# A raw Bass DLRM tower: indirect gathers plus one-hot lookups of seven small tables, pairwise dot products in PSUM, and a three-layer MLP with hand-written semaphores

A Trainium2 kernel in raw Bass, reviewed for correctness before it was run.

## The reference

~~~python
import numpy as np
import jax
import jax.numpy as jnp
def _softmax(x, axis=-1):
    return jax.nn.softmax(x, axis=axis)
def _gelu(x):
    return jax.nn.gelu(x, approximate=True)
def _silu(x):
    return jax.nn.silu(x)
def _sigmoid(x):
    return jax.nn.sigmoid(x)
def _layernorm(x, axis=-1, eps=1e-05):
    m = jnp.mean(x, axis=axis, keepdims=True)
    v = jnp.var(x, axis=axis, keepdims=True)
    return (x - m) / jnp.sqrt(v + eps)
def _scatter_add(tgt, idx, src, axis=0):
    return tgt.at[idx].add(src)
def _segment_sum(src, seg, n):
    return jax.ops.segment_sum(src, seg, n)
kernel_name = 'mk_dlrm_tower_d1_rec_r8_4ba464'
def setup_inputs(seed: int=0):
    np.random.seed(seed)
    _w = jnp.asarray
    def _rec_inputs():
        import jax
        import jax.numpy as jnp
        _tk = jax.random.key(seed)
        ids = jnp.stack([jax.random.randint(jax.random.fold_in(_tk, 200 + f), (512,), 0, v, jnp.int32) for f, v in enumerate([125000, 1000, 1250, 1250, 1250, 1000, 1250, 1000, 1250, 1000, 12500, 12500, 1000, 12500, 1250, 1250, 12500, 12500, 1000, 1250, 12500, 1250, 12500, 12500, 1000, 1000])], axis=1)
        tbl_0 = 0.05 * jax.random.normal(jax.random.fold_in(_tk, 500 + 0), (125000, 128), jnp.float32)
        tbl_1 = 0.05 * jax.random.normal(jax.random.fold_in(_tk, 500 + 1), (1000, 128), jnp.float32)
        tbl_2 = 0.05 * jax.random.normal(jax.random.fold_in(_tk, 500 + 2), (1250, 128), jnp.float32)
        tbl_3 = 0.05 * jax.random.normal(jax.random.fold_in(_tk, 500 + 3), (1250, 128), jnp.float32)
        tbl_4 = 0.05 * jax.random.normal(jax.random.fold_in(_tk, 500 + 4), (1250, 128), jnp.float32)
        tbl_5 = 0.05 * jax.random.normal(jax.random.fold_in(_tk, 500 + 5), (1000, 128), jnp.float32)
        tbl_6 = 0.05 * jax.random.normal(jax.random.fold_in(_tk, 500 + 6), (1250, 128), jnp.float32)
        tbl_7 = 0.05 * jax.random.normal(jax.random.fold_in(_tk, 500 + 7), (1000, 128), jnp.float32)
        tbl_8 = 0.05 * jax.random.normal(jax.random.fold_in(_tk, 500 + 8), (1250, 128), jnp.float32)
        tbl_9 = 0.05 * jax.random.normal(jax.random.fold_in(_tk, 500 + 9), (1000, 128), jnp.float32)
        tbl_10 = 0.05 * jax.random.normal(jax.random.fold_in(_tk, 500 + 10), (12500, 128), jnp.float32)
        tbl_11 = 0.05 * jax.random.normal(jax.random.fold_in(_tk, 500 + 11), (12500, 128), jnp.float32)
        tbl_12 = 0.05 * jax.random.normal(jax.random.fold_in(_tk, 500 + 12), (1000, 128), jnp.float32)
        tbl_13 = 0.05 * jax.random.normal(jax.random.fold_in(_tk, 500 + 13), (12500, 128), jnp.float32)
        tbl_14 = 0.05 * jax.random.normal(jax.random.fold_in(_tk, 500 + 14), (1250, 128), jnp.float32)
        tbl_15 = 0.05 * jax.random.normal(jax.random.fold_in(_tk, 500 + 15), (1250, 128), jnp.float32)
        tbl_16 = 0.05 * jax.random.normal(jax.random.fold_in(_tk, 500 + 16), (12500, 128), jnp.float32)
        tbl_17 = 0.05 * jax.random.normal(jax.random.fold_in(_tk, 500 + 17), (12500, 128), jnp.float32)
        tbl_18 = 0.05 * jax.random.normal(jax.random.fold_in(_tk, 500 + 18), (1000, 128), jnp.float32)
        tbl_19 = 0.05 * jax.random.normal(jax.random.fold_in(_tk, 500 + 19), (1250, 128), jnp.float32)
        tbl_20 = 0.05 * jax.random.normal(jax.random.fold_in(_tk, 500 + 20), (12500, 128), jnp.float32)
        tbl_21 = 0.05 * jax.random.normal(jax.random.fold_in(_tk, 500 + 21), (1250, 128), jnp.float32)
        tbl_22 = 0.05 * jax.random.normal(jax.random.fold_in(_tk, 500 + 22), (12500, 128), jnp.float32)
        tbl_23 = 0.05 * jax.random.normal(jax.random.fold_in(_tk, 500 + 23), (12500, 128), jnp.float32)
        tbl_24 = 0.05 * jax.random.normal(jax.random.fold_in(_tk, 500 + 24), (1000, 128), jnp.float32)
        tbl_25 = 0.05 * jax.random.normal(jax.random.fold_in(_tk, 500 + 25), (1000, 128), jnp.float32)
        _rk = jax.random.fold_in(_tk, 7)
        r_dense_x = -0.000514642 + 1.00011 * jax.random.normal(jax.random.fold_in(_rk, 101), (512, 128), jnp.float32)
        W_top1 = 0.0456912 * jax.random.normal(jax.random.fold_in(_tk, 801), (479, 512), jnp.float32)
        W_top2 = 0.0441942 * jax.random.normal(jax.random.fold_in(_tk, 802), (512, 256), jnp.float32)
        W_top3 = 0.0625 * jax.random.normal(jax.random.fold_in(_tk, 803), (256, 1), jnp.float32)
        b_top1 = jnp.zeros((512,), jnp.float32)
        b_top2 = jnp.zeros((256,), jnp.float32)
        return (r_dense_x, ids, tbl_0, tbl_1, tbl_2, tbl_3, tbl_4, tbl_5, tbl_6, tbl_7, tbl_8, tbl_9, tbl_10, tbl_11, tbl_12, tbl_13, tbl_14, tbl_15, tbl_16, tbl_17, tbl_18, tbl_19, tbl_20, tbl_21, tbl_22, tbl_23, tbl_24, tbl_25, W_top1, b_top1, W_top2, b_top2, W_top3)
    r_dense_x, ids, tbl_0, tbl_1, tbl_2, tbl_3, tbl_4, tbl_5, tbl_6, tbl_7, tbl_8, tbl_9, tbl_10, tbl_11, tbl_12, tbl_13, tbl_14, tbl_15, tbl_16, tbl_17, tbl_18, tbl_19, tbl_20, tbl_21, tbl_22, tbl_23, tbl_24, tbl_25, W_top1, b_top1, W_top2, b_top2, W_top3 = _rec_inputs()
    def _L0_rec_setup():
        import jax, jax.numpy as jnp
        import numpy as np
        F = 26
        D = 128
        B = 2048
        _TRIU_I, _TRIU_J = np.triu_indices(F + 1, k=1)
        _TRIU_I = jnp.asarray(_TRIU_I)
        _TRIU_J = jnp.asarray(_TRIU_J)
        key = jax.random.key(seed)
        k1, k2 = jax.random.split(key)
        sparse_x = jax.random.normal(k1, (B, F, D), dtype=jnp.float32)
        dense_x = jax.random.normal(k2, (B, D), dtype=jnp.float32)
        return {'sparse_x': sparse_x, 'dense_x': dense_x}
    _L0_rec_all = _L0_rec_setup()
    _L0_rec_in = {k: v for k, v in _L0_rec_all.items() if k in ()}
    del _L0_rec_all
    return {'r_dense_x': r_dense_x, 'ids': ids, 'tbl_0': tbl_0, 'tbl_1': tbl_1, 'tbl_2': tbl_2, 'tbl_3': tbl_3, 'tbl_4': tbl_4, 'tbl_5': tbl_5, 'tbl_6': tbl_6, 'tbl_7': tbl_7, 'tbl_8': tbl_8, 'tbl_9': tbl_9, 'tbl_10': tbl_10, 'tbl_11': tbl_11, 'tbl_12': tbl_12, 'tbl_13': tbl_13, 'tbl_14': tbl_14, 'tbl_15': tbl_15, 'tbl_16': tbl_16, 'tbl_17': tbl_17, 'tbl_18': tbl_18, 'tbl_19': tbl_19, 'tbl_20': tbl_20, 'tbl_21': tbl_21, 'tbl_22': tbl_22, 'tbl_23': tbl_23, 'tbl_24': tbl_24, 'tbl_25': tbl_25, 'W_top1': W_top1, 'b_top1': b_top1, 'W_top2': W_top2, 'b_top2': b_top2, 'W_top3': W_top3}
def reference(r_dense_x, ids, tbl_0, tbl_1, tbl_2, tbl_3, tbl_4, tbl_5, tbl_6, tbl_7, tbl_8, tbl_9, tbl_10, tbl_11, tbl_12, tbl_13, tbl_14, tbl_15, tbl_16, tbl_17, tbl_18, tbl_19, tbl_20, tbl_21, tbl_22, tbl_23, tbl_24, tbl_25, W_top1, b_top1, W_top2, b_top2, W_top3):
    import jax
    import jax.numpy as jnp
    def _L0_rec_ref(sparse_x, dense_x):
        import jax, jax.numpy as jnp
        import numpy as np
        F = 26
        D = 128
        B = 2048
        _TRIU_I, _TRIU_J = np.triu_indices(F + 1, k=1)
        _TRIU_I = jnp.asarray(_TRIU_I)
        _TRIU_J = jnp.asarray(_TRIU_J)
        combined = jnp.concatenate([sparse_x, dense_x[:, None, :]], axis=1)
        interact = jnp.einsum('bfd,bgd->bfg', combined, combined)
        return interact[:, _TRIU_I, _TRIU_J]
    e = jnp.stack([tbl_0[ids[:, 0]], tbl_1[ids[:, 1]], tbl_2[ids[:, 2]], tbl_3[ids[:, 3]], tbl_4[ids[:, 4]], tbl_5[ids[:, 5]], tbl_6[ids[:, 6]], tbl_7[ids[:, 7]], tbl_8[ids[:, 8]], tbl_9[ids[:, 9]], tbl_10[ids[:, 10]], tbl_11[ids[:, 11]], tbl_12[ids[:, 12]], tbl_13[ids[:, 13]], tbl_14[ids[:, 14]], tbl_15[ids[:, 15]], tbl_16[ids[:, 16]], tbl_17[ids[:, 17]], tbl_18[ids[:, 18]], tbl_19[ids[:, 19]], tbl_20[ids[:, 20]], tbl_21[ids[:, 21]], tbl_22[ids[:, 22]], tbl_23[ids[:, 23]], tbl_24[ids[:, 24]], tbl_25[ids[:, 25]]], axis=1)
    z = _L0_rec_ref(e, r_dense_x)
    z = z.reshape(z.shape[0], -1)
    h = jnp.concatenate([z, r_dense_x], axis=1)
    h = jnp.maximum(h @ W_top1 + b_top1, 0.0)
    h = jnp.maximum(h @ W_top2 + b_top2, 0.0)
    y = h @ W_top3
    return y
_drawn_inputs = setup_inputs
def setup_inputs(seed=0):
    import zlib
    import numpy as np
    out = dict(_drawn_inputs(seed))
    spreads = {'b_top1': (0.0, 0.1), 'b_top2': (0.0, 0.1)}
    factors = {}
    for name, (base, spread) in spreads.items():
        noise = np.random.default_rng([zlib.crc32(name.encode()), seed]).standard_normal(out[name].shape)
        drawn = base * np.exp(spread * noise) if base else spread * noise
        out[name] = jnp.asarray(drawn.astype(out[name].dtype))
    for name, factor in factors.items():
        out[name] = (out[name] * factor).astype(out[name].dtype)
    return out
~~~

## The kernel

A first version; none has passed the check yet.

The kernel looks up 26 embeddings per sample. Nineteen tables go through indirect DMA and a PE transpose, and seven 1000-row tables go through exact one-hot matmuls on a three-way bf16 split. Each group of four samples then gets one Gram matmul, whose useful blocks ScalarE and VectorE move into a `PAIRS` layout matching a host-permuted `W_top1`. The MLP for tile t-1 runs on TensorE under the pair moves of tile t, and the five engines are ordered only by explicit semaphores.

~~~python
from contextlib import ExitStack
import concourse.bass as bass
from concourse import mybir
F32 = mybir.dt.float32
F16 = mybir.dt.float16
BF16 = mybir.dt.bfloat16
U32 = mybir.dt.uint32
I32 = mybir.dt.int32
ALU = mybir.AluOpType
ACT = mybir.ActivationFunctionType
P = 128
BATCH = 512
D = 128
TILES = BATCH // P
NTAB = 26
NVEC = NTAB + 1
SLOTS = 32
PART_COLS = 7
QUAD = 4
NCOL = NVEC - 1
HALF = 64
H1, H2 = 512, 256
HC1, HC2 = H1 // P, H2 // P
BANK = 512
HOT = [1, 5, 7, 9, 12, 18, 24]
HOT_PARTS = 125
COLD = [f for f in range(NTAB) if f not in HOT]
GROUP = 4
SLOT_FIELD = [NTAB] + COLD + HOT
TURNED = 1 + len(COLD)
GROUPS = [list(range(a, min(a + GROUP, TURNED))) for a in range(0, TURNED, GROUP)]
NG = len(GROUPS)
PART_RANGE = [(1 + PART_COLS * s, min(NVEC, 1 + PART_COLS * (s + 1))) for s in range(4)]
def build(nc, x, ids, ids_t, tables, w1_pairs, w1_dense, b1, w2, b2, w3, out):
    hot_rows = [tables[f].shape[0] // HOT_PARTS for f in HOT]
    max_chunks = max(hot_rows)
    n_hot = len(HOT)
    with ExitStack() as ctx:
        def sb(name, shape, dt):
            return ctx.enter_context(nc.sbuf_tensor(name, shape, dt))
        def psum(name, shape, dt=F32):
            return ctx.enter_context(nc.psum_tensor(name, shape, dt))
        def sem(name):
            return ctx.enter_context(nc.semaphore(name))
        idx = sb("idx", [P, TILES, NTAB], U32)
        rows = sb("rows", [P, TILES, TURNED, D], F32)
        ident = sb("ident", [P, P], F32)
        XT = sb("XT", [P, BATCH, SLOTS], F32)
        denseT = sb("denseT", [P, BATCH], F32)
        PAIRS = sb("PAIRS", [P, PART_COLS, BATCH], F32)
        W1P = sb("W1P", [P, PART_COLS, H1], F32)
        W1D = sb("W1D", [P, H1], F32)
        W2 = sb("W2", [P, HC1, H2], F32)
        W3 = sb("W3", [P, HC2], F32)
        B1 = sb("B1", [P, HC1], F32)
        B2 = sb("B2", [P, HC2], F32)
        h1 = sb("h1", [P, 2, HC1, P], F32)
        h2 = sb("h2", [P, 2, HC2, P], F32)
        y = sb("y", [1, BATCH], F32)
        hot_tab = [sb(f"hot_tab{i}", [P, max_chunks * D], F32) for i in range(2)]
        hot_rest = [sb(f"hot_rest{i}", [P, max_chunks * D], F32) for i in range(2)]
        hot_low = [sb(f"hot_low{i}", [P, max_chunks * D], BF16) for i in range(2)]
        hot_ids = [sb(f"hot_ids{i}", [P, BATCH], I32) for i in range(2)]
        hot_idsf = sb("hot_idsf", [P, BATCH], F16)
        onehot = [sb(f"onehot{i}", [P, max_chunks, BATCH], BF16) for i in range(2)]
        row_no_i = {n: sb(f"row_no_i{n}", [P, n], I32) for n in sorted(set(hot_rows))}
        row_no = {n: sb(f"row_no{n}", [P, n], F32) for n in sorted(set(hot_rows))}
        turn_ps = [psum(f"turn_ps{i}", [P, BANK]) for i in range(2)]
        gram_ps = psum("gram_ps", [P, 4, BANK])
        h1_ps = psum("h1_ps", [P, HC1, P])
        h2_ps = psum("h2_ps", [P, BANK])
        idx_in = sem("idx_in")
        dense_in = sem("dense_in")
        w1_in = sem("w1_in")
        w2_in = sem("w2_in")
        bias_in = sem("bias_in")
        hot_in = [sem(f"hot_in{i}") for i in range(2)]
        gathered = [sem(f"gathered{g}") for g in range(NG)]
        ident_zero = sem("ident_zero")
        ident_ready = sem("ident_ready")
        iota_ready = sem("iota_ready")
        row_no_ready = sem("row_no_ready")
        cleared = sem("cleared")
        rest_ready = sem("rest_ready")
        low_ready = sem("low_ready")
        idsf_ready = sem("idsf_ready")
        onehot_ready = sem("onehot_ready")
        turned = sem("turned")
        turn_read = {"act": sem("turn_read_act"), "dve": sem("turn_read_dve")}
        gram_ready = sem("gram_ready")
        pairs_act = sem("pairs_act")
        pairs_dve = sem("pairs_dve")
        h1_sum = sem("h1_sum")
        h1_ready = sem("h1_ready")
        h2_sum = sem("h2_sum")
        h2_ready = sem("h2_ready")
        y_sum = sem("y_sum")
        y_ready = sem("y_ready")
        stored = sem("stored")
        block = ctx.enter_context(nc.Block())
        early = [("turn", 0, g) for g in range(NG)] + [("turn", 1, g) for g in range(NG)]
        fills = []
        for n in range(n_hot):
            fills.append(("hot", n))
            if n >= 1 and n - 1 < len(early):
                fills.append(early[n - 1])
        done_early = max(0, n_hot - 1)
        before_gram = [[] for _ in range(TILES)]
        before_gram[0] = early[done_early:NG]
        next_tile = [[] for _ in range(TILES)]
        next_tile[0] = early[max(done_early, NG):]
        for t in range(1, TILES - 1):
            next_tile[t] = [("turn", t + 1, g) for g in range(NG)]
        fills += before_gram[0]
        for t in range(TILES):
            fills += next_tile[t]
        fill_no = {item: i for i, item in enumerate(fills)}
        n_first = len(fills) - sum(len(later) for later in next_tile)
        reader = ["act"] * n_first + ["dve"] * (len(fills) - n_first)
        def wait_emptied(eng, upto):
            for who in ("act", "dve"):
                count = reader[:upto + 1].count(who)
                if count:
                    eng.wait_ge(turn_read[who], count)
        def fills_for_tile(t):
            return max(fill_no[i] for i in [("hot", n) for n in range(n_hot)] + [("turn", t, g) for g in range(NG)])
        def gather_count(g):
            return sum(1 for s in GROUPS[g] if s > 0)
        @block.sync
        def _(sp):
            sp.dma_start(idx[:], ids.bitcast(U32).rearrange("(t p) f -> p t f", p=P)).then_inc(idx_in, 16)
            def load_hot(n):
                if n >= 2:
                    sp.wait_ge(turned, fill_no[("hot", n - 2)] + 1)
                f, c = HOT[n], hot_rows[n]
                sp.dma_start(hot_tab[n % 2][0:HOT_PARTS, 0:c * D],
                             tables[f].rearrange("(p c) d -> p (c d)", c=c)).then_inc(hot_in[n % 2], 16)
                sp.dma_start(hot_ids[n % 2][:], ids_t[f:f + 1, :].broadcast_to([P, BATCH])).then_inc(hot_in[n % 2], 16)
            load_hot(0)
            load_hot(1)
            sp.dma_start(rows[:, :, 0, :], x.rearrange("(t p) d -> p t d", p=P)).then_inc(dense_in, 16)
            load_hot(2)
            sp.dma_start(W1P[:], w1_pairs).then_inc(w1_in, 16)
            sp.dma_start(W1D[:], w1_dense).then_inc(w1_in, 16)
            sp.dma_start(W2[:], w2.rearrange("(c p) n -> p c n", p=P)).then_inc(w2_in, 16)
            with nc.allow_non_contiguous_dma(reason="a few hundred words of biases and W_top3"):
                sp.dma_start(W3[:], w3.rearrange("(c p) n -> p (c n)", p=P)).then_inc(w2_in, 16)
                sp.dma_start(B1[:], b1.rearrange("(c p) -> p c", p=P)).then_inc(bias_in, 16)
                sp.dma_start(B2[:], b2.rearrange("(c p) -> p c", p=P)).then_inc(bias_in, 16)
            for n in range(3, n_hot):
                load_hot(n)
            sp.wait_ge(y_ready, TILES)
            sp.dma_start(out.rearrange("b o -> o b"), y[:]).then_inc(stored, 16)
            sp.wait_ge(stored, 16)
        @block.gpsimd
        def _(pool):
            pool.wait_ge(ident_zero, 1)
            pool.affine_select(out=ident[:], in_=ident[:], compare_op=ALU.not_equal, fill=1.0, base=0,
                               pattern=[[-1, P]], channel_multiplier=1).then_inc(ident_ready, 1)
            for n in sorted(row_no_i):
                pool.iota(row_no_i[n][:], pattern=[[1, n]], base=0, channel_multiplier=n).then_inc(iota_ready, 1)
            pool.wait_ge(idx_in, 16)
            for t in range(TILES):
                for g in range(NG):
                    if t:
                        pool.wait_ge(gathered[g], 16 * gather_count(g) * t)
                    for s in GROUPS[g]:
                        if s:
                            f = SLOT_FIELD[s]
                            pool.indirect_dma_start(
                                rows[:, t, s, :], None, tables[f],
                                bass.IndirectOffsetOnAxis(ap=idx[:, t, f:f + 1], axis=0)).then_inc(gathered[g], 16)
        def empty_bank(eng, copy, i):
            eng.wait_ge(turned, i + 1)
            ps = turn_ps[i % 2]
            item = fills[i]
            if item[0] == "hot":
                copy(XT[:, :, TURNED + item[1]], ps[:]).then_inc(turn_read[reader[i]], 1)
                return
            _, t, g = item
            s0, n = GROUPS[g][0], len(GROUPS[g])
            here = slice(t * P, (t + 1) * P)
            if s0 == 0:
                copy(denseT[:, here], ps[:, 0:P])
            copy(XT[:, here, s0:s0 + n].rearrange("d s f -> d f s"),
                 ps[:, 0:n * P].rearrange("d (f s) -> d f s", f=n)).then_inc(turn_read[reader[i]], 1)
        def move_pairs(eng, copy, t, half, quads, done):
            eng.wait_ge(gram_ready, 2 * t + half + 1)
            for j in quads:
                for s in range(4):
                    lo, hi = PART_RANGE[s]
                    src = gram_ps[32 * j:32 * j + 32, :, 0:QUAD * QUAD * NCOL] \
                        .rearrange("a k (q n) -> a k q n", q=QUAD)[:, :, :, j * NCOL + lo - 1:j * NCOL + hi - 1]
                    b0 = t * P + half * HALF
                    dst = PAIRS[32 * s:32 * s + 32, 0:hi - lo, b0:b0 + HALF] \
                        .rearrange("a n (k q j) -> a k q j n", q=QUAD, j=QUAD)[:, :, :, j, :]
                    last = copy(dst, src)
            last.then_inc(done, 1)
        @block.scalar
        def _(act):
            def copy(dst, src):
                return nc.scalar.copy(dst, src)
            def relu1(t, n):
                act.wait_ge(h1_sum, t + 1)
                nc.scalar.activation(h1[:, t % 2, n, :], h1_ps[:, n, :], ACT.Relu,
                                     bias=B1[:, n:n + 1]).then_inc(h1_ready, 1)
            def relu2(t):
                for n in range(HC2):
                    act.wait_ge(h2_sum, t + 1)
                    nc.scalar.activation(h2[:, t % 2, n, :], h2_ps[:, n * P:(n + 1) * P], ACT.Relu,
                                         bias=B2[:, n:n + 1]).then_inc(h2_ready, 1)
                act.wait_ge(y_sum, t + 1)
                copy(y[0:1, t * P:(t + 1) * P], h2_ps[0:1, H2:H2 + P]).then_inc(y_ready, 1)
            for i in range(n_first):
                empty_bank(act, copy, i)
            act.wait_ge(bias_in, 32)
            for t in range(TILES):
                move_pairs(act, copy, t, 0, (0, 1), pairs_act)
                if t:
                    for n in range(HC1):
                        relu1(t - 1, n)
                move_pairs(act, copy, t, 1, (0, 1), pairs_act)
                if t:
                    relu2(t - 1)
            for n in range(HC1):
                relu1(TILES - 1, n)
            relu2(TILES - 1)
        @block.vector
        def _(dve):
            def copy(dst, src):
                return nc.vector.tensor_copy(dst, src)
            nc.vector.memset(ident[:], 0.0).then_inc(ident_zero, 1)
            nc.vector.memset(XT[:, :, NVEC:SLOTS], 0.0).then_inc(cleared, 1)
            lo, hi = PART_RANGE[3]
            nc.vector.memset(PAIRS[96:128, hi - lo:PART_COLS, :], 0.0).then_inc(cleared, 1)
            for k, n in enumerate(sorted(row_no_i)):
                dve.wait_ge(iota_ready, k + 1)
                copy(row_no[n][:], row_no_i[n][:]).then_inc(row_no_ready, 1)
            dve.wait_ge(row_no_ready, len(row_no))
            for n in range(n_hot):
                b, c = n % 2, hot_rows[n]
                part = slice(0, HOT_PARTS)
                dve.wait_ge(hot_in[b], 32 * (n // 2 + 1))
                if n >= 2:
                    dve.wait_ge(turned, fill_no[("hot", n - 2)] + 1)
                if n >= 1:
                    dve.wait_ge(onehot_ready, sum(hot_rows[:n]))
                copy(hot_idsf[:], hot_ids[b][:]).then_inc(idsf_ready, 1)
                high = hot_tab[b][part, 0:c * D].bitcast(BF16)[:, 1::2]
                nc.vector.tensor_tensor(hot_rest[b][part, 0:c * D], hot_tab[b][part, 0:c * D], high,
                                        ALU.subtract).then_inc(rest_ready, 1)
                dve.wait_ge(idsf_ready, n + 1)
                for k in range(c):
                    nc.vector.tensor_scalar(onehot[b][part, k, :], hot_idsf[part, :], row_no[c][part, k:k + 1], None,
                                            ALU.is_equal).then_inc(onehot_ready, 1)
                dve.wait_ge(rest_ready, n + 1)
                mid = hot_rest[b][part, 0:c * D].bitcast(BF16)[:, 1::2]
                nc.vector.tensor_tensor(hot_low[b][part, 0:c * D], hot_rest[b][part, 0:c * D], mid,
                                        ALU.subtract).then_inc(low_ready, 1)
            for t in range(TILES):
                move_pairs(dve, copy, t, 0, (2, 3), pairs_dve)
                if t == 0:
                    for item in next_tile[0]:
                        empty_bank(dve, copy, fill_no[item])
                move_pairs(dve, copy, t, 1, (2, 3), pairs_dve)
                if t:
                    for item in next_tile[t]:
                        empty_bank(dve, copy, fill_no[item])
        @block.tensor
        def _(pe):
            pe.wait_ge(ident_ready, 1)
            def bank_free(i):
                if i >= 2:
                    wait_emptied(pe, i - 2)
            def fill(item):
                i = fill_no[item]
                ps = turn_ps[i % 2]
                bank_free(i)
                if item[0] == "hot":
                    n = item[1]
                    b, c = n % 2, hot_rows[n]
                    part = slice(0, HOT_PARTS)
                    words = [hot_tab[b][part, 0:c * D].bitcast(BF16), hot_rest[b][part, 0:c * D].bitcast(BF16)]
                    pe.wait_ge(rest_ready, n + 1)
                    for which in range(3):
                        if which == 2:
                            pe.wait_ge(low_ready, n + 1)
                        for k in range(c):
                            if which == 0:
                                pe.wait_ge(onehot_ready, sum(hot_rows[:n]) + k + 1)
                            if which < 2:
                                w = words[which][:, 2 * k * D + 1:2 * (k + 1) * D:2]
                            else:
                                w = hot_low[b][part, k * D:(k + 1) * D]
                            last = nc.tensor.matmul(ps[:], w, onehot[b][part, k, :],
                                                    start=(which == 0 and k == 0), stop=(which == 2 and k == c - 1))
                    last.then_inc(turned, 1)
                    return
                _, t, g = item
                if gather_count(g):
                    pe.wait_ge(gathered[g], 16 * gather_count(g) * (t + 1))
                if GROUPS[g][0] == 0:
                    pe.wait_ge(dense_in, 16)
                for k, s in enumerate(GROUPS[g]):
                    last = nc.tensor.transpose(ps[:, k * P:(k + 1) * P], rows[:, t, s, :], ident[:])
                last.then_inc(turned, 1)
            def gram(t, half):
                wait_emptied(pe, fills_for_tile(t))
                b = 2 * t + half
                if b:
                    pe.wait_ge(pairs_act, b)
                    pe.wait_ge(pairs_dve, b)
                for q in range(HALF // QUAD):
                    s0 = t * P + half * HALF + q * QUAD
                    four = XT[:, s0:s0 + QUAD, :]
                    o = (q % QUAD) * QUAD * NCOL
                    last = nc.tensor.matmul(gram_ps[:, q // QUAD, o:o + QUAD * NCOL],
                                            four.rearrange("d s f -> d (s f)"), four[:, :, 1:NVEC],
                                            start=True, stop=True)
                last.then_inc(gram_ready, 1)
            def layer1(t, s0, ns, final):
                here = slice(t * P + s0, t * P + s0 + ns)
                if t and s0 == 0:
                    pe.wait_ge(h1_ready, HC1 * t)
                for n in range(HC1):
                    hid = slice(n * P, (n + 1) * P)
                    o = h1_ps[:, n, s0:s0 + ns]
                    nc.tensor.matmul(o, W1D[:, hid], denseT[:, here], start=True, stop=False)
                    for k in range(PART_COLS):
                        last = nc.tensor.matmul(o, W1P[:, k, hid], PAIRS[:, k, here], start=False,
                                                stop=(k == PART_COLS - 1))
                if final:
                    last.then_inc(h1_sum, 1)
            def layer23(t):
                if t:
                    pe.wait_ge(y_ready, t)
                for n in range(HC2):
                    for k in range(HC1):
                        if n == 0:
                            pe.wait_ge(h1_ready, HC1 * t + k + 1)
                        last = nc.tensor.matmul(h2_ps[:, n * P:(n + 1) * P], W2[:, k, n * P:(n + 1) * P],
                                                h1[:, t % 2, k, :], start=(k == 0), stop=(k == HC1 - 1))
                last.then_inc(h2_sum, 1)
                pe.wait_ge(h2_ready, HC2 * (t + 1))
                for k in range(HC2):
                    last = nc.tensor.matmul(h2_ps[0:1, H2:H2 + P], W3[:, k:k + 1], h2[:, t % 2, k, :],
                                            start=(k == 0), stop=(k == HC2 - 1))
                last.then_inc(y_sum, 1)
            for item in fills[:n_first]:
                fill(item)
            pe.wait_ge(cleared, 2)
            pe.wait_ge(w1_in, 32)
            pe.wait_ge(w2_in, 32)
            for t in range(TILES):
                gram(t, 0)
                if t:
                    pe.wait_ge(pairs_act, 2 * t)
                    layer1(t - 1, 0, P, True)
                else:
                    for item in next_tile[0]:
                        fill(item)
                gram(t, 1)
                if t:
                    for item in next_tile[t]:
                        fill(item)
                    layer23(t - 1)
            t = TILES - 1
            pe.wait_ge(pairs_act, 2 * t + 1)
            pe.wait_ge(pairs_dve, 2 * t + 1)
            layer1(t, 0, HALF, False)
            pe.wait_ge(pairs_act, 2 * t + 2)
            pe.wait_ge(pairs_dve, 2 * t + 2)
            layer1(t, HALF, HALF, True)
            layer23(t)
def pair_rows():
    rows = []
    slot = {f: s for s, f in enumerate(SLOT_FIELD)}
    n = 0
    for i in range(NVEC):
        for j in range(i + 1, NVEC):
            a, g = sorted((slot[i], slot[j]))
            s, k = divmod(g - 1, PART_COLS)
            rows.append((32 * s + a, k, n))
            n += 1
    return rows, n
def kernel(**inputs):
    import numpy as _np
    import concourse.bacc as _bacc
    from concourse import mybir as _mybir
    from concourse.bass_utils import run_bass_kernel_spmd as _run
    nc = _bacc.Bacc("TRN2", target_bir_lowering=False, num_devices=1)
    arrays, args = {}, {}
    def give(name, a):
        a = _np.ascontiguousarray(a)
        arrays[f"in_{name}_dram"] = a
        args[name] = nc.dram_tensor(f"in_{name}_dram", a.shape, _mybir.dt.from_np(a.dtype), kind="ExternalInput").ap()
        return args[name]
    x = give("r_dense_x", inputs["r_dense_x"])
    ids = give("ids", inputs["ids"])
    ids_t = give("ids_t", _np.asarray(inputs["ids"]).T)
    tables = [give(f"tbl_{f}", inputs[f"tbl_{f}"]) for f in range(NTAB)]
    w1 = _np.asarray(inputs["W_top1"])
    where, n_pairs = pair_rows()
    p, k, r = (_np.array(c) for c in zip(*where))
    w1_pairs = _np.zeros((P, PART_COLS, H1), w1.dtype)
    w1_pairs[p, k] = w1[r]
    w1p = give("w1_pairs", w1_pairs)
    w1d = give("w1_dense", w1[n_pairs:])
    b1 = give("b_top1", inputs["b_top1"])
    w2 = give("W_top2", inputs["W_top2"])
    b2 = give("b_top2", inputs["b_top2"])
    w3 = give("W_top3", inputs["W_top3"])
    out = nc.dram_tensor("out_0_dram", (BATCH, 1), _mybir.dt.float32, kind="ExternalOutput").ap()
    build(nc, x, ids, ids_t, tables, w1p, w1d, b1, w2, b2, w3, out)
    r = _run(nc, [arrays], core_ids=[0])
    return r.results[0]["out_0_dram"]
~~~

## The check

The check is the build for the chip, then a run in the instruction-level simulator with its race detector on. The run must end, and the outputs must be finite and agree with the reference within bounds. The ways it can end:

A. it passes
B. a data race: two accesses to the same memory (SBUF, PSUM or DRAM) that nothing orders, a PSUM bank conflict among them
C. a semaphore race: a wait that different increments can meet, or an increment or clear that is not ordered with a wait and can change what the wait sees
D. deadlock or hang: instructions wait on each other for ever, whether the build finds the cycle, the simulator stops, or the run times out
E. NaN or inf turns up in an output or on the way
F. wrong values: finite, but they differ from the reference by more than the check allows
G. a read of memory that was never written or still holds another tile's data, or an access out of bounds
H. the build refuses the kernel: no space, an operand or instruction that the hardware rules do not allow, or a check of the builder such as low-precision accumulation
I. the chip stops the program with an error

## The review, before the run

**Space.** SBUF sums to about 194,600 bytes per partition (`XT` 65,536, `rows` 40,960, `onehot` 16,384). That is below the 208 KiB the Trainium skill's SBUF page gives as usable. PSUM is 2+4+1+1 = 8 banks, exactly full.

**Fill schedule.** `hot_rows` is 8 for all seven tables and `NG`=5. `fills` has 27 items, and `n_first`=13 are read by ScalarE. `next_tile` holds 4, 5, 5 and 0 items, read by VectorE. PE, ScalarE and VectorE all walk this order.
- `bank_free(i)` waits for every reader up to i-2, split between the two `turn_read` semaphores, so the ScalarE-to-VectorE handover at i=13 is covered.
- `gram` for t=0..3 needs ScalarE counts 12, 13, 13, 13 and VectorE counts 0, 4, 9, 14. Each is reached earlier in the readers' programs.

**Hot path.**
- `load_hot(n)` waits for `turned` of n-2. PE raises it after waiting on `rest_ready`, `onehot_ready` and `low_ready`, so VectorE's reads of `hot_tab` and `hot_ids` are ordered transitively.
- `hot_in[b]` gains 32 per use and is waited on only at full totals.
- `hot_idsf` has one buffer; `dve.wait_ge(onehot_ready, sum(hot_rows[:n]))` covers its reuse, and `idsf_ready` covers the read after the write.
- Row p*8+k matches both the iota and the `(p c) d` load. Only 125 partitions are read, and all are written.
- The truncated high, middle and low bf16 parts restore the fp32 value. Ids up to 999 are exact in fp16.

**Gathers.** `gathered[g]` gains 48 (g=0) or 64 per tile. Pool waits for the full earlier round before the next, and PE waits for full rounds. The dense slot has its own `dense_in`.

**Gram and pairs.**
- Four matmuls of 104 columns fill 416 of 512 in each bank, and each is complete in itself.
- `gram` waits for both `pairs_act` and `pairs_dve` at b=2t+half before overwriting.
- Sample 16k+4q+j agrees on both sides of `move_pairs`.
- Slots 27..31 of `XT` and `PAIRS[96:128, 5:7]` are zeroed and waited on through `cleared`, so zero weights never meet NaN.
- `pair_rows` places (a, g) at row 32s+a, column k with g-1=7s+k, matching `PART_RANGE`.

**MLP.**
- `h1_ps` is rewritten only after `h1_ready` reaches 4t. Its accumulation groups run one after another, so a start flag clearing the bank's bits harms no open group.
- `h2_ps` also holds the y row; `h2_ready` and `y_ready` serialise PE against ScalarE there.
- `relu2(t-1)` waits for `y_sum`, which protects the reuse of `h1` and `h2`.
- The last tile's two halves each wait for both pair semaphores.
- Every product is fp32 or an exact split, so tolerance is not a concern.

**Deadlock.** At t=1, PE needs pairs 2, then pairs 3, then VectorE's emptying of fill 17, which follows `move_pairs(1,1)` and `gram_ready` 4. PE issues that gram before its fills. ScalarE runs `relu1(0)` between its two moves, and `layer1(0)` precedes `gram(1,1)`. No cycle. `load_hot(2)` holds the weight loads back only until the first fill.

**Least trust.** `move_pairs`: ScalarE and VectorE read the same four gram banks at once. ScalarE takes j=0,1 (partitions 0–63) and VectorE j=2,3 (64–127), so the quadrants are disjoint. The Trainium skill's PSUM page says different quadrants of one bank run clean. The two engines' `PAIRS` writes interleave by pairs of words, and `layer1(t-1)` reads between strided writes of tile t. Both are disjoint by element; a detector working on bounding ranges or whole banks would object.

Lesser doubts concern the builder: `bitcast(BF16)[:, 1::2]`, the slice `2 * k * D + 1:2 * (k + 1) * D:2` (128 elements by Python counting), a three-dimensional moving operand against a two-dimensional output, and the `(c n)` merge with n=1 for `W3`.

A 0.68, B 0.10, C 0.03, D 0.03, E 0.01, F 0.04, G 0.02, H 0.08, I 0.01

Forecast: A.

## The result

The version passed the check.

## Why

The pass shows that the build accepted the kernel, that no cycle stopped it, that the race detector raised nothing, and that the values agree. The reasons below come from reading the code. No earlier try and no run with a part left out is shown, so every slip named here is not run.

**The order around the second Gram of tile 0.** PE issues `gram(0, 0)`, then the four fills 13 to 16 of `next_tile[0]`, then `gram(0, 1)`. Fill 15 needs fill 13 emptied, through `wait_emptied(pe, i - 2)`. VectorE matches this with its own `if t == 0:` branch, which empties those fills between its two `move_pairs` calls. For later tiles PE issues both Grams before the fills, and VectorE does both moves first. If VectorE kept the later order at tile 0, PE would wait at fill 15 for `turn_read["dve"]`. VectorE would wait for `gram_ready` 2, which PE raises only after those fills. That is a deadlock.

**Two engines on the Gram banks.** ScalarE takes quads `(0, 1)`, partitions 0 to 63. VectorE takes `(2, 3)`, partitions 64 to 127. Before PE overwrites the banks it runs both `pe.wait_ge(pairs_act, b)` and `pe.wait_ge(pairs_dve, b)`. Leaving one out would, on some trips, let the next Gram overwrite half the partitions while they are still being read. Splitting the work by columns of each bank instead of by quad could have put both engines in one bank and quadrant at once.

**`layer1` behind the moves.** In the loop, `layer1(t - 1, 0, P, True)` is preceded by a wait on `pairs_act` only. VectorE's share is covered because `gram(t, 0)` has already waited for `pairs_dve` at 2t. The last tile has no later Gram, so it waits for both semaphores before each half. The waits at 2t + 1 repeat those of `gram(t, 1)`. Without the `pairs_dve` wait at 2t + 2, the second half's matmuls could read `PAIRS` early.

**Completion counts of DMAs.** `hot_in[b]` is shared by loads n and n+2. The later pair is issued only after `turned` for n, and so after VectorE has consumed the full total for n. `gathered[g]` is kept in rounds by `pool.wait_ge(gathered[g], 16 * gather_count(g) * t)`. Without that line, increments from a later tile's gathers could satisfy PE's wait for the current tile.

**Single `hot_idsf` buffer.** `dve.wait_ge(onehot_ready, sum(hot_rows[:n]))` orders all reads of the old ids before the new copy. `dve.wait_ge(idsf_ready, n + 1)` orders the copy before its readers.

**Exactness of the one-hot lookup.** Truncating twice to the upper halfword leaves at most eight significant bits for `hot_low`, so three bf16 terms rebuild the fp32 word. Ids stop at 999, which fp16 holds exactly. With bf16 for `hot_idsf`, most ids above 256 would be rounded, and their lookups would select the wrong row or none.

**Padding.** XT slots 27 to 31 and `PAIRS[96:128, 5:7]` are zeroed, and `pe.wait_ge(cleared, 2)` holds the first Gram. A missing memset would let matmuls read memory that was never written.

The evidence does not settle which waits are needed. `pe.wait_ge(pairs_act, 2 * t)` in the loop repeats one that `gram(t, 0)` has made. It does not show the numeric margin either, nor whether the detector compares exact elements or something coarser that these patterns also satisfy.

## On a chip

No chip run is shown. The concurrent reads of the Gram banks by ScalarE and VectorE rest on the Trainium skill's PSUM page, which measured different quadrants of one bank as clean on trn2. Letting one increment on the last of several copies stand for the earlier ones, as in `last.then_inc(done, 1)`, rests on in-order completion within an engine, and the pass shows that only for the simulator.

## The review in hindsight

The forecast was right. The deciding step was treating the overlap in `move_pairs` as a question of quadrants: j=0,1 against j=2,3 gives disjoint partitions, and both engines' counts gate the overwrite. The fill arithmetic, 27 fills with 13 for ScalarE and ScalarE counts of 12, 13, 13, 13, also checks out line by line.

The deadlock section has a real gap. Of the main loop it traces only "At t=1" and then says "No cycle". Tile 0 runs in a different order: PE's fills stand between its two Grams, and VectorE has a separate `if t == 0:` branch to match. That trip needs its own trace, since fill 15 waits on VectorE before `gram(0, 1)` exists. The code closes it, but the review did not.

The review also left unsaid why `layer1(t - 1)` is safe after a wait on `pairs_act` alone. The `pairs_dve` wait inside the preceding `gram(t, 0)` is what covers it.

The 0.08 on a build refusal rested on slicing and rearrange forms that the build accepted.

## What to carry to other kernels

When two engines walk a shared work list, write out each engine's order for every trip that has its own branch, the first and last above all, and check that the waits interleave there. When two engines read one PSUM bank at once, split them by 32-partition quadrant and make the next writer wait on both. When a loop iteration waits on only one of two producers, find the earlier wait on the same engine that covers the other, and check that the code after the loop still has it. Where several DMAs share a semaphore, check that a new round is issued only after the full total of the previous round has arrived.
